# A change to a kernel

A Trainium2 kernel in raw Bass. Each change is traced through the code before it is run; then its result is given, and at the end why.

## The inputs

From the reference program:

~~~python
kernel_name = 'mk_dlrm_tower_d1_rec_r8_851d7a'
~~~

The reference program's inputs, by name, type and shape:

~~~text
dense_ctx: float32 [2048, 16]
ids: int32 [2048, 40]
tbl_0: float32 [1000, 64]
tbl_1: float32 [12500, 64]
tbl_2: float32 [1250, 64]
tbl_3: float32 [1250, 64]
tbl_4: float32 [125000, 64]
tbl_5: float32 [12500, 64]
tbl_6: float32 [12500, 64]
tbl_7: float32 [1000, 64]
tbl_8: float32 [125000, 64]
tbl_9: float32 [12500, 64]
tbl_10: float32 [1000, 64]
tbl_11: float32 [1000, 64]
tbl_12: float32 [1000, 64]
tbl_13: float32 [125000, 64]
tbl_14: float32 [1000, 64]
tbl_15: float32 [1250, 64]
tbl_16: float32 [1250, 64]
tbl_17: float32 [12500, 64]
tbl_18: float32 [1000, 64]
tbl_19: float32 [1250, 64]
tbl_20: float32 [1000, 64]
tbl_21: float32 [1000, 64]
tbl_22: float32 [1250, 64]
tbl_23: float32 [12500, 64]
tbl_24: float32 [1250, 64]
tbl_25: float32 [12500, 64]
tbl_26: float32 [12500, 64]
tbl_27: float32 [1000, 64]
tbl_28: float32 [1250, 64]
tbl_29: float32 [1000, 64]
tbl_30: float32 [1000, 64]
tbl_31: float32 [1000, 64]
tbl_32: float32 [1000, 64]
tbl_33: float32 [1000, 64]
tbl_34: float32 [1000, 64]
tbl_35: float32 [1000, 64]
tbl_36: float32 [1000, 64]
tbl_37: float32 [1000, 64]
tbl_38: float32 [1000, 64]
tbl_39: float32 [1000, 64]
W_top1: float32 [796, 512]
b_top1: float32 [512]
W_top2: float32 [512, 256]
b_top2: float32 [256]
W_top3: float32 [256, 1]
L0_rec_param: float32 [64, 780, 64]
~~~

## The kernel

This version passes the check below.

~~~python
from contextlib import ExitStack
from itertools import product
import concourse.bass as bass
import numpy as np
from concourse import mybir
F32 = mybir.dt.float32
I32 = mybir.dt.int32
ALU = mybir.AluOpType
ACT = mybir.ActivationFunctionType
AX = mybir.AxisListType
P = 128
FIELDS = 40
E = 64
B = 2048
CH = 512
NCH = B // CH
BT = CH // P
DENSE = 16
H1, H2 = 512, 256
DUOS = FIELDS // 2
FIELD_AT = list(range(34, 40)) + list(range(34))
HOT = [0, 1, 2]
WARMING = 5
ACT_ONES = [3, 5, 9, 11, 15]
VOCAB = 1000
PIECES = 8
PIECE = VOCAB // PIECES
MOST = PIECE // 16 * 16
ROWS = 8
ROW_DUOS = [[0, 1, 2, 3], [4, 5, 6, 7]]
KEPT = ROW_DUOS[0] + ROW_DUOS[1]
HALVES = len(ROW_DUOS)
SIDE = ROWS // 2
BATCH = 4
NB = FIELDS * FIELDS // 32
NU = BATCH * NB
class Chunk:
    def __init__(self, second, dve_sums, order, pool_sums=()):
        self.samples = [(m, 0) for m in range(SIDE, DUOS)] + [(m, 1) for m in range(second, DUOS)]
        self.samples.sort()
        self.field_units = []
        for m in range(DUOS):
            done = [d for x, h in self.samples if x == m for d in ROW_DUOS[h]]
            self.field_units += [("full", m, k) for k in range(m) if k not in done]
            if m % 2:
                self.field_units.append(("diag", m - 1, m))
        self.nf = len(self.field_units) // BATCH
        self.ns = len(self.samples)
        self.dve_sums = dve_sums
        self.pool_sums = list(pool_sums)
        self.act_sums = [i for i in range(self.ns) if i not in dve_sums and i not in pool_sums]
        self.batches = []
        for n, x in enumerate(order):
            self.batches.append(("fields" if x == "f" else "samples", order[:n].count(x)))
        self.at = {x: n for n, x in enumerate(self.batches)}
        assert self.batches[-1] == ("fields", self.nf - 1) and order.count("s") == self.ns and len(order) == NB
        self.first = {}
        self.last = {}
        for u in range(NU):
            kind, x = self.batches[u // BATCH]
            used = self.field_units[BATCH * x + u % BATCH][1:] if kind == "fields" else self.samples[x][:1]
            for d in used:
                self.last[d] = u
            for d in range(max(used) + 1):
                self.first.setdefault(d, u)
        self.fgroups = -(-self.nf // 8)
        self.sgroups = -(-self.ns // 8)
        self.groups = [(kind, g) for g in range(4) for kind in ("fields", "samples")]
        self.groups = [x for x in self.groups if x[1] < (self.fgroups if x[0] == "fields" else self.sgroups)]
        ends = [("samples", self.sgroups - 1), ("fields", self.fgroups - 1)]
        self.groups = [x for x in self.groups if x not in ends] + ends
        self.group_no = {x: n for n, x in enumerate(self.groups)}
KINDS = [
    Chunk(second=16, dve_sums=[1, 5, 8, 11, 15, 18], order="ffssfffsffsfsfsffsfsffsfsfsffsfsffsfsfsffsfsffsfsf"),
    Chunk(second=14, dve_sums=[2, 5, 7, 9, 11, 14, 16, 19], order="ffsfsffsfsfsfsfsffsfsfsfsfsfsffsfsfsfsfsffsfsfsfsf"),
    Chunk(second=10, dve_sums=[0, 3, 6, 8, 9, 13, 15], order="ffssfffsssfsfsfsfsfssfsfsfsfsfsffsssfsfsfsfssfsfsf", pool_sums=[17, 19, 22, 24]),
]
KIND_OF = [0, 1, 1, 2]
CHUNKS = [KINDS[x] for x in KIND_OF]
FIELDS_BEFORE = [sum(x.nf for x in CHUNKS[:c]) for c in range(NCH)]
QUADS = BATCH // 2
SLOTS = 16
GROUP_BATCHES = SLOTS // QUADS
PER_GROUP = P // (2 * ROWS)
NG = 7
DENSE_ROW = P - DENSE
for _kind in KINDS:
    assert len(_kind.groups) == NG and 2 * ROWS * _kind.ns <= P * _kind.sgroups - DENSE
ZGROUPS_BEFORE = [sum(x.fgroups for x in CHUNKS[:c]) for c in range(NCH + 1)]
SGROUPS_BEFORE = [sum(x.sgroups for x in CHUNKS[:c]) for c in range(NCH)]
ALL_SGROUPS = [(c, g) for c in range(NCH) for g in range(CHUNKS[c].sgroups)]
SUM_PLACES = 2
RING = 3
PROD = 6
DPROD = 5
APROD = 6
POOL_PROD = 4
POOL_LATE = 10
FOLDS = 5
SLACK = 1
LAYER_BATCHES = (9, 14, 19, 24, 29, 35, 41)
RAW = 4
STAGE = 4
ZS = 9
TURN = 10
LEAD = 12
FIRST_LEAD = 4
SUM_AT = {}
for _c in range(NCH):
    for _b, (_kind, _x) in enumerate(CHUNKS[_c].batches):
        if _kind == "fields" and (_c, _x) != (NCH - 1, CHUNKS[_c].nf - 1):
            _next = CHUNKS[_c].batches[(_b + 1) % NB][0]
            SUM_AT[NU * _c + BATCH * _b + (6 if _next == "samples" else 5)] = (_c, _x)
def apart(at):
    return not any(at - 4 <= x <= at for x in SUM_AT)
AUX_AT = {}
DUO_AT = {}
_at = -TURN
for _c in range(NCH):
    _first = CHUNKS[_c].first
    _early = min(_first[_d] - TURN * _d for _d in range(DUOS))
    for _d in range(DUOS):
        _at = max(_at + TURN - 1, NU * _c + TURN * _d + _early - (LEAD if _c else FIRST_LEAD))
        _at = max(0, min(_at, NU * _c + _first[_d]))
        DUO_AT[_c, _d] = _at
        if _at < NU * _c + _first[_d] - 4:
            DUO_AT[_c, _d] = next((_at + u for u in (0, 1, -1, 2, -2, 3) if apart(_at + u)), _at)
        AUX_AT.setdefault(DUO_AT[_c, _d], []).append(("duo", _c, _d))
def clear(at):
    return not any(at - 5 < x < at + 4 for x in AUX_AT)
def place(at, use):
    AUX_AT.setdefault(next((u for u in range(at, at + 12) if clear(u)), at), []).append(use)
BACK_AT = (3, 5, 6)
for _at, _d in zip(BACK_AT, HOT):
    AUX_AT.setdefault(_at, []).append(("back", 0, _d))
LAYERS = [("h1", 0), ("h1", 1), ("h1", 2), ("h1", 3), ("h2", 0), ("h2", 1), ("y", 0)]
for _c in range(NCH - 1):
    for _b, (_x, _n) in zip(LAYER_BATCHES, LAYERS):
        place(NU * (_c + 1) + BATCH * _b, (_x, _c, _n))
REDUCE_AT = {}
ROOM = {"h1": 5, "h2": 3}
_waiting = []
for _n in range(NCH * NU):
    _c, _u = divmod(_n, NU)
    _kind, _x = CHUNKS[_c].batches[_u // BATCH]
    if _kind == "samples" and _x in CHUNKS[_c].dve_sums:
        _waiting.append((_c, _x, _u % BATCH))
    _room = (_n in SUM_AT) + sum(ROOM.get(x[0], 0) for x in AUX_AT.get(_n + 1, ()))
    if _n == NCH * NU - 1 or len(_waiting) == DPROD:
        _room = max(_room, len(_waiting) if _n == NCH * NU - 1 else 1)
    for _ in range(min(_room, len(_waiting))):
        REDUCE_AT.setdefault(_n, []).append(_waiting.pop(0))
ACT_AT = {}
_at = 0
for _c in range(NCH):
    for _i in CHUNKS[_c].act_sums:
        for _t in range(BATCH):
            _at = max(_at + 3, 4 * (NB * _c + CHUNKS[_c].at["samples", _i] + 1) + 2 * _t + SLACK)
            ACT_AT.setdefault(_at // 4, []).append((_c, _i, _t))
_last = {}
for _n, _sums in ACT_AT.items():
    for _c, _i, _t in _sums:
        _last[_c, _i // PER_GROUP] = max(_last.get((_c, _i // PER_GROUP), 0), BATCH * _n + 6)
for _n, _sums in REDUCE_AT.items():
    for _c, _i, _t in _sums:
        _last[_c, _i // PER_GROUP] = max(_last.get((_c, _i // PER_GROUP), 0), _n + 4)
for _i in CHUNKS[-1].pool_sums:
    _x = NCH - 1, _i // PER_GROUP
    _last[_x] = max(_last.get(_x, 0), NU * (NCH - 1) + BATCH * CHUNKS[-1].at["samples", _i] + 3 + POOL_LATE)
for _c, _g in sorted(_last):
    if (_c, _g) != (NCH - 1, CHUNKS[-1].sgroups - 1):
        place(_last[_c, _g], ("turn", _c, _g))
AUX = [x for at in sorted(AUX_AT) for x in AUX_AT[at]]
AUX_NO = {x: n for n, x in enumerate(AUX)}
PLACE = {}
FREED = {}
_until = []
for _c in range(NCH):
    for _d in range(0, DUOS, 2):
        _free = [n for n, last in enumerate(_until) if last + RING + 1 < DUO_AT[_c, _d]]
        _n = _free[0] if _free else len(_until)
        FREED[_c, _d] = _until[_n] if _free else None
        _until[_n : _n + 1] = [NU * _c + max(CHUNKS[_c].last[_d], CHUNKS[_c].last[_d + 1])]
        PLACE[_c, _d], PLACE[_c, _d + 1] = 2 * _n, 2 * _n + 1
PLACES = 2 * len(_until)
GATHERS = [(_c, _d) for _c in range(NCH) for _d in range(DUOS) if _c or _d not in HOT]
STAGED = [x for x in GATHERS if x[1] not in KEPT]
def pair_index(r, c):
    return r * (2 * FIELDS - 1 - r) // 2 + c - r - 1
def fm_mlp_kernel(nc, dense_t, ids_t, hot_ids, tables, param_b, W1g, b1t, W2t, b2t, W3t, out):
    out_v = out.rearrange("(a n) o -> a (n o)", n=CH)
    with ExitStack() as ctx:
        def sb(name, shape, dt=F32):
            return ctx.enter_context(nc.sbuf_tensor(name, shape, dt))
        def sem(name):
            return ctx.enter_context(nc.semaphore(name))
        ident = sb("ident", [P, P])
        sel = sb("sel", [P, 62])
        idx = sb("idx", [P, NCH, FIELDS, BT], I32)
        kept = sb("kept", [P, 2, HALVES, BT, SIDE * P])
        stage = sb("stage", [P, STAGE, BT, P])
        emb = sb("emb", [P, PLACES, CH])
        raw = sb("raw", [P, RAW, BATCH * P])
        prod = sb("prod", [P, PROD, 2, CH])
        act_prod = sb("act_prod", [P, APROD, 2, CH])
        dve_prod = sb("dve_prod", [P, DPROD, 2, CH])
        sums = sb("sums", [P, BT, SUM_PLACES * P])
        z = sb("z", [P, ZS, CH])
        W1 = sb("W1", [P, NG, H1])
        W2 = sb("W2", [P, H1 // P, H2])
        W3 = sb("W3", [P, H2 // P])
        b1 = sb("b1", [P, H1 // P])
        b2 = sb("b2", [P, H2 // P])
        h1 = sb("h1", [P, H1 // P, CH])
        h2 = sb("h2", [P, H2 // P, CH])
        y_out = h1[0:1, 0, :]
        codes = sb("codes", [P, PIECES])
        less = sb("less", [P, PIECES])
        ring = ctx.enter_context(nc.psum_tensor("ring", [P, RING, 2, CH], F32))
        z_ps = ctx.enter_context(nc.psum_tensor("z_ps", [P, CH], F32))
        aux = ctx.enter_context(nc.psum_tensor("aux", [P, CH], F32))
        first_idx_loaded = sem("first_idx_loaded")
        idx_loaded = sem("idx_loaded")
        ids_loaded = sem("ids_loaded")
        ids_cast = sem("ids_cast")
        ids_zero = sem("ids_zero")
        rows_made = sem("rows_made")
        ids_spread = sem("ids_spread")
        hot_loaded = [sem(f"hot_loaded{i}") for i in range(len(HOT))]
        codes_made = sem("codes_made")
        codes_negated = sem("codes_negated")
        dve_ones = sem("dve_ones")
        act_ones = sem("act_ones")
        act_offs = sem("act_offs")
        act_ids_copied = sem("act_ids_copied")
        hot_used = sem("hot_used")
        consts_loaded = sem("consts_loaded")
        next_W1_loaded = sem("next_W1_loaded")
        consts_made = sem("consts_made")
        ident_zero = sem("ident_zero")
        sel_zero = sem("sel_zero")
        sums_zero = sem("sums_zero")
        pool_waited = sem("pool_waited")
        kept_gathered = [[sem(f"kept_gathered{i}_{j}") for j in range(len(KEPT))] for i in range(2)]
        stage_gathered = [sem(f"stage_gathered{i}") for i in range(STAGE)]
        raw_loaded = [sem(f"raw_loaded{i}") for i in range(RAW)]
        unit_ready = sem("unit_ready")
        prod_done = sem("prod_done")
        act_reduced = sem("act_reduced")
        dve_reduced = sem("dve_reduced")
        pool_folded = sem("pool_folded")
        pool_reduced = sem("pool_reduced")
        group_summed = sem("group_summed")
        z_saved = sem("z_saved")
        dense_loaded = sem("dense_loaded")
        aux_ready = sem("aux_ready")
        aux_saved = sem("aux_saved")
        tail_ready = sem("tail_ready")
        tail_saved = sem("tail_saved")
        stored = sem("stored")
        def staged(c, d):
            if d in KEPT:
                half, at = divmod(KEPT.index(d), SIDE)
                return kept[:, c % 2, half, :, P * at : P * at + P], kept_gathered[c % 2][KEPT.index(d)], (
                    c // 2 - (d in HOT and c % 2 == 0)
                )
            n = STAGED.index((c, d))
            return stage[:, n % STAGE, :, :], stage_gathered[n % STAGE], n // STAGE
        def hot_table(j, side):
            at = j * 2 * CH + side * PIECES * E
            return act_prod.rearrange("p a b n -> p (a b n)")[0:PIECE, at : at + PIECES * E]
        def hot_side(side):
            return slice(E * side, E * side + len(HOT))
        hot_ids_i = h1.bitcast(I32)[:, 2, :]
        hot_ids_f = h1[:, 3, :]
        hot_rows = h1[:, 0, :].rearrange("p (j n) -> p j n", n=P)
        def act_ids(j):
            return dve_prod[0:PIECE, j, 1, :]
        def act_tmp(n):
            return dve_prod[0:PIECE, n % 2, 0, :]
        def spread_id(j, side):
            return ring[:, j, side, :]
        def one_hot(side, k):
            return (kept[0:PIECE, 1, k // BT, k % BT, :], z[0:PIECE, k, :])[side]
        def z_place(c, kind, g):
            return (NG * c + CHUNKS[c].group_no[kind, g]) % ZS
        def z_tenant(c, kind, g):
            return (NG * c + CHUNKS[c].group_no[kind, g] - ZS) // NG
        def sampled(c, i, t):
            if i in CHUNKS[c].pool_sums:
                return BT * CHUNKS[c].pool_sums.index(i) + t
            if i in CHUNKS[c].dve_sums:
                return BT * (sum(len(x.dve_sums) for x in CHUNKS[:c]) + CHUNKS[c].dve_sums.index(i)) + t
            return BT * (sum(len(x.act_sums) for x in CHUNKS[:c]) + CHUNKS[c].act_sums.index(i)) + t
        def dve_group_end(c, g):
            mine = sum(1 for i in CHUNKS[c].dve_sums if i < PER_GROUP * (g + 1))
            return BT * (sum(len(x.dve_sums) for x in CHUNKS[:c]) + mine)
        def act_group_end(c, g):
            mine = sum(1 for i in CHUNKS[c].act_sums if i < PER_GROUP * (g + 1))
            return BT * (sum(len(x.act_sums) for x in CHUNKS[:c]) + mine)
        def pool_group_end(c, g):
            return BT * sum(1 for i in CHUNKS[c].pool_sums if i < PER_GROUP * (g + 1))
        def pool_prod(n):
            half, t = divmod(n % POOL_PROD, 2)
            return kept[:, NCH % 2, half, 2 * t : 2 * t + 2, :]
        def field_prod(c, j, t):
            return prod[:, (BATCH * (FIELDS_BEFORE[c] + j) + t) % PROD, :, :]
        def sums_place(c, g):
            return P * ((SGROUPS_BEFORE[c] + g) % SUM_PLACES)
        def sums_of(c, i):
            at = sums_place(c, i // PER_GROUP) + 2 * ROWS * (i % PER_GROUP)
            return slice(at, at + 2 * ROWS)
        def sums_tenant(c, i):
            n = SGROUPS_BEFORE[c] + i // PER_GROUP - SUM_PLACES
            return ALL_SGROUPS[n] if n >= 0 else None
        def h1_bank(m):
            return ring[:, (NCH * NU - RING + m // 2) % RING, m % 2, :]
        def h2_bank(m):
            return ring[:, (NCH * NU - 1) % RING, m, :]
        block = ctx.enter_context(nc.Block())
        @block.sync
        def _(sp):
            def load_weights(n):
                if n >= RAW:
                    sp.wait_ge(unit_ready, BATCH * (n - RAW + 1))
                sp.dma_start(raw[:, n % RAW, :], param_b[NB * KIND_OF[n // NB] + n % NB]).then_inc(raw_loaded[n % RAW], 16)
            def load_dense(c):
                tenant = z_tenant(c, "samples", CHUNKS[c].sgroups - 1)
                if tenant >= 0:
                    sp.wait_ge(aux_ready, AUX_NO["h1", tenant, H1 // P - 1] + 1)
                else:
                    sp.wait_ge(aux_ready, AUX_NO["duo", 0, HOT[-1]] + 1)
                sp.dma_start(
                    z[DENSE_ROW:, z_place(c, "samples", CHUNKS[c].sgroups - 1), :], dense_t[:, CH * c : CH * c + CH]
                ).then_inc(dense_loaded, 16)
            sp.dma_start(idx[:, 0, :, :], ids_t[:, 0, :, :]).then_inc(first_idx_loaded, 16)
            for side in range(2):
                sp.dma_start(hot_ids_i[hot_side(side)], hot_ids[side]).then_inc(ids_loaded, 16)
            for j, d in enumerate(HOT):
                for side in range(2):
                    whole = tables[2 * d + side].rearrange("(p k) e -> p (k e)", k=PIECES)
                    for at, to in ((0, MOST), (MOST, PIECE)):
                        sp.dma_start(hot_table(j, side)[at:to], whole[at:to]).then_inc(hot_loaded[j], 16)
            for n in range(RAW):
                load_weights(n)
            sp.dma_start(idx[:, 1:, :, :], ids_t[:, 1:, :, :]).then_inc(idx_loaded, 16)
            for n in range(RAW, 3 * RAW):
                load_weights(n)
            sp.dma_start(b1[:], b1t).then_inc(consts_loaded, 16)
            sp.dma_start(b2[:], b2t).then_inc(consts_loaded, 16)
            sp.dma_start(W3[:], W3t).then_inc(consts_loaded, 16)
            sp.dma_start(W1[:], W1g[0]).then_inc(consts_loaded, 16)
            sp.dma_start(W2[:], W2t).then_inc(consts_loaded, 16)
            for n in range(3 * RAW, NCH * NB):
                load_weights(n)
                if n % NB == LAYER_BATCHES[-1]:
                    load_dense(n // NB)
                c = n // NB - 1
                if n % NB == LAYER_BATCHES[-1] and c >= 0 and KIND_OF[c] != KIND_OF[c + 1]:
                    sp.wait_ge(aux_ready, AUX_NO["h1", c, H1 // P - 1] + 1)
                    sp.dma_start(W1[:], W1g[KIND_OF[c + 1]]).then_inc(next_W1_loaded, 16)
        @block.gpsimd
        def _(pool):
            pool.memset(ident[:], 0.0).then_inc(ident_zero, 1)
            pool.wait_ge(ident_zero, 1)
            pool.affine_select(
                out=ident[:], in_=ident[:], compare_op=ALU.not_equal, fill=1.0, base=0, pattern=[[-1, P]],
                channel_multiplier=1,
            ).then_inc(consts_made, 1)
            pool.iota(
                codes[:], pattern=[[1, PIECES]], base=0, channel_multiplier=PIECES, allow_small_or_imprecise_dtypes=True
            ).then_inc(codes_made, 1)
            pool.wait_ge(first_idx_loaded, 16)
            pool.sem_inc(pool_waited, 1)
            for n, (c, d) in enumerate(GATHERS):
                to, landed, times = staged(c, d)
                if n == DUOS - len(HOT):
                    pool.wait_ge(idx_loaded, 16)
                    pool.wait_ge(aux_ready, AUX_NO["duo", 0, HOT[-1]] + 1)
                if d in KEPT:
                    if c >= 2:
                        pool.wait_ge(prod_done, NU * (c - 2) + BATCH * (CHUNKS[c - 2].at["samples", CHUNKS[c - 2].ns - 1] + 1))
                elif STAGED.index((c, d)) >= STAGE:
                    tenant = STAGED[STAGED.index((c, d)) - STAGE]
                    pool.wait_ge(aux_ready, AUX_NO["duo", tenant[0], tenant[1]] + 1)
                for i, (f, t) in enumerate(product((2 * d, 2 * d + 1), range(BT))):
                    if n and i == (0 if c else 1):
                        _, landed_last, times_last = staged(*GATHERS[n - 1])
                        pool.wait_ge(landed_last, 16 * 2 * BT * (times_last + 1))
                        pool.sem_inc(pool_waited, 1)
                    pool.indirect_dma_start(
                        to[:, t, E * (f % 2) : E * (f % 2) + E], None, tables[f],
                        bass.IndirectOffsetOnAxis(ap=idx[:, c, f, t : t + 1], axis=0),
                    ).then_inc(landed, 16)
            for n, (i, t) in enumerate(product(CHUNKS[NCH - 1].pool_sums, range(BT))):
                c = NCH - 1
                pool.wait_ge(aux_ready, AUX_NO["turn", sums_tenant(c, i)[0], sums_tenant(c, i)[1]] + 1)
                pool.wait_ge(prod_done, NU * c + BATCH * CHUNKS[c].at["samples", i] + t + 1)
                part = pool_prod(n).rearrange("p a (j e) -> p (a j) e", e=E)
                half = E // 2
                for fold in range(FOLDS):
                    pool.tensor_tensor(
                        part[:, :, :half], part[:, :, :half], part[:, :, half : 2 * half], ALU.add
                    ).then_inc(pool_folded, 1)
                    pool.wait_ge(pool_folded, FOLDS * n + fold + 1)
                    half //= 2
                pool.tensor_tensor(sums[:, t, sums_of(c, i)], part[:, :, 0], part[:, :, 1], ALU.add).then_inc(
                    pool_reduced, 1
                )
        @block.scalar
        def _(act):
            def save_aux(kind, c, n):
                act.wait_ge(aux_ready, AUX_NO[kind, c, n] + 1)
                if kind == "duo":
                    if n % 2 == 0 and FREED[c, n] is not None:
                        act.wait_ge(prod_done, FREED[c, n] + 1)
                    act.activation(emb[:, PLACE[c, n], :], aux[:], ACT.Copy).then_inc(aux_saved, 1)
                elif kind == "back":
                    act.activation(staged(c, n)[0], aux.rearrange("p (t n) -> p t n", n=P), ACT.Copy).then_inc(aux_saved, 1)
                elif kind == "turn":
                    if z_tenant(c, "samples", n) >= 0:
                        act.wait_ge(aux_ready, AUX_NO["h1", z_tenant(c, "samples", n), H1 // P - 1] + 1)
                    rows = DENSE_ROW if n == CHUNKS[c].sgroups - 1 else P
                    act.activation(z[0:rows, z_place(c, "samples", n), :], aux[0:rows, :], ACT.Copy).then_inc(aux_saved, 1)
                elif kind == "h1":
                    if (c, n) == (0, 0):
                        act.wait_ge(consts_loaded, 16 * 5)
                    elif n == 0:
                        act.wait_ge(stored, 16 * c)
                    act.activation(h1[:, n, :], aux[:], ACT.Relu, bias=b1[:, n : n + 1]).then_inc(aux_saved, 1)
                elif kind == "h2":
                    act.activation(h2[:, n, :], aux[:], ACT.Relu, bias=b2[:, n : n + 1]).then_inc(aux_saved, 1)
                else:
                    act.activation(y_out, aux[0:1, :], ACT.Copy).then_inc(aux_saved, 1)
                    act.wait_ge(aux_saved, AUX_NO[kind, c, n] + 1)
                    act.dma_start(out_v[c : c + 1, :], y_out).then_inc(stored, 16)
            def save_z(c, g):
                act.wait_ge(group_summed, ZGROUPS_BEFORE[c] + g + 1)
                if z_tenant(c, "fields", g) >= 0:
                    act.wait_ge(aux_ready, AUX_NO["h1", z_tenant(c, "fields", g), H1 // P - 1] + 1)
                act.activation(z[:, z_place(c, "fields", g), :], z_ps[:], ACT.Copy).then_inc(z_saved, 1)
            def reduce(c, i, t):
                tenant = sums_tenant(c, i)
                if tenant is None:
                    act.wait_ge(sums_zero, 1)
                else:
                    act.wait_ge(aux_ready, AUX_NO["turn", tenant[0], tenant[1]] + 1)
                act.wait_ge(prod_done, NU * c + BATCH * CHUNKS[c].at["samples", i] + t + 1)
                for j in range(2 * ROWS):
                    at = E * (j % ROWS)
                    part = act_prod[:, sampled(c, i, t) % APROD, j // ROWS, at : at + E]
                    at = sums_of(c, i).start + j
                    op = act.activation(part, part, ACT.Copy, accum_out=sums[:, t, at : at + 1])
                op.then_inc(act_reduced, 1)
            for j in range(len(HOT)):
                act.wait_ge(ids_spread, 2 * j + 2)
                act.activation(act_ids(j), spread_id(j, 1)[0:PIECE], ACT.Copy).then_inc(act_ids_copied, 1)
            act.wait_ge(act_ids_copied, len(HOT))
            act.wait_ge(codes_negated, 1)
            for n in range(len(HOT) * len(ACT_ONES) + 1):
                if n < len(HOT) * len(ACT_ONES):
                    j, m = divmod(n, len(ACT_ONES))
                    k = ACT_ONES[m] // 2
                    if n >= 2:
                        act.wait_ge(act_ones, n - 1)
                    act.activation(act_tmp(n), act_ids(j), ACT.Abs, bias=less[0:PIECE, k : k + 1]).then_inc(act_offs, 1)
                if n == 0:
                    continue
                j, m = divmod(n - 1, len(ACT_ONES))
                i = ACT_ONES[m]
                if j and i == 2 * PIECES - 1:
                    act.wait_ge(aux_ready, AUX_NO["duo", 0, HOT[j - 1]] + 1)
                elif j:
                    act.wait_ge(hot_used, (2 * PIECES - 1) * (j - 1) + i + 1)
                act.wait_ge(act_offs, n)
                act.activation(one_hot(1, i // 2), act_tmp(n - 1), ACT.Relu, bias=1.0, scale=-1.0).then_inc(act_ones, 1)
                if j and m == 0:
                    save_aux("duo", 0, HOT[j - 1])
            for n in range(NCH * NB):
                for x in ACT_AT.get(n, ()):
                    reduce(*x)
                for u in range(BATCH * n, BATCH * n + BATCH):
                    for kind, c, i in AUX_AT.get(u, ()):
                        if (kind, c) != ("duo", 0) or i not in HOT[:-1]:
                            save_aux(kind, c, i)
                    if u in SUM_AT:
                        c, j = SUM_AT[u]
                        if j % GROUP_BATCHES == GROUP_BATCHES - 1 or j == CHUNKS[c].nf - 1:
                            save_z(c, j // GROUP_BATCHES)
            last = NCH - 1
            for n in range(NCH * NB, max(ACT_AT) + 1):
                for x in ACT_AT.get(n, ()):
                    reduce(*x)
            save_z(last, CHUNKS[last].fgroups - 1)
            act.wait_ge(tail_ready, 1)
            act.wait_ge(stored, 16 * last)
            act.activation(
                z[0:DENSE_ROW, z_place(last, "samples", CHUNKS[last].sgroups - 1), :], aux[0:DENSE_ROW, :], ACT.Copy
            ).then_inc(tail_saved, 1)
            for m in range(H1 // P):
                act.wait_ge(tail_ready, 1 + m + 1)
                act.activation(h1[:, m, :], h1_bank(m), ACT.Relu, bias=b1[:, m : m + 1]).then_inc(
                    tail_saved, 1
                )
            for m in range(H2 // P):
                act.wait_ge(tail_ready, 1 + H1 // P + m + 1)
                act.activation(h2[:, m, :], h2_bank(m), ACT.Relu, bias=b2[:, m : m + 1]).then_inc(tail_saved, 1)
            act.wait_ge(tail_ready, 1 + H1 // P + H2 // P + 1)
            act.activation(y_out, aux[0:1, :], ACT.Copy).then_inc(tail_saved, 1)
            act.wait_ge(tail_saved, 1 + H1 // P + H2 // P + 1)
            act.dma_start(out_v[last : last + 1, :], y_out).then_inc(stored, 16)
            act.wait_ge(stored, 16 * NCH)
        @block.vector
        def _(dve):
            def reduce(c, i, t):
                tenant = sums_tenant(c, i)
                if tenant is None:
                    dve.wait_ge(sums_zero, 1)
                else:
                    dve.wait_ge(aux_ready, AUX_NO["turn", tenant[0], tenant[1]] + 1)
                dve.wait_ge(prod_done, NU * c + BATCH * CHUNKS[c].at["samples", i] + t + 1)
                made = dve_prod[:, sampled(c, i, t) % DPROD, :, :].rearrange("p a (j e) -> p (a j) e", e=E)
                dve.tensor_reduce(sums[:, t, sums_of(c, i)], made, AX.X, ALU.add).then_inc(dve_reduced, 1)
            dve.memset(hot_ids_f, 0.0).then_inc(ids_zero, 1)
            dve.wait_ge(consts_made, 1)
            for side in range(2):
                rows = slice(E * side, E * side + E)
                dve.tensor_copy(
                    hot_rows[rows], ident[rows, E * side : E * side + BT].unsqueeze(2).to_broadcast([E, BT, P])
                ).then_inc(rows_made, 1)
            dve.wait_ge(ids_zero, 1)
            dve.wait_ge(ids_loaded, 16 * 2)
            for side in range(2):
                dve.tensor_copy(hot_ids_f[hot_side(side)], hot_ids_i[hot_side(side)]).then_inc(ids_cast, 1)
            dve.memset(sel[:], 0.0).then_inc(sel_zero, 1)
            dve.wait_ge(sel_zero, 1)
            dve.memset(sel[0:E, 30:31], 1.0).then_inc(consts_made, 1)
            dve.memset(sel[E:P, 31:32], 1.0).then_inc(consts_made, 1)
            dve.wait_ge(codes_made, 1)
            dve.tensor_scalar(less[:], codes[:], -1.0, None, ALU.mult).then_inc(codes_negated, 1)
            for j in range(len(HOT)):
                for k, side in product(range(PIECES), range(2)):
                    i = 2 * k + side
                    if i in ACT_ONES:
                        continue
                    if j and i == 2 * PIECES - 1:
                        dve.wait_ge(aux_ready, AUX_NO["duo", 0, HOT[j - 1]] + 1)
                    elif j:
                        dve.wait_ge(hot_used, (2 * PIECES - 1) * (j - 1) + i + 1)
                    if k == 0 and side == 0:
                        dve.wait_ge(ids_spread, 2 * j + 1)
                    elif k == 0:
                        dve.wait_ge(act_ids_copied, j + 1)
                    dve.tensor_scalar(
                        one_hot(side, k), spread_id(j, side)[0:PIECE], codes[0:PIECE, k : k + 1], None, ALU.is_equal
                    ).then_inc(dve_ones, 1)
            dve.memset(sums[:], 0.0).then_inc(sums_zero, 1)
            for n in range(NCH * NU):
                c, u = divmod(n, NU)
                kind, x = CHUNKS[c].batches[u // BATCH]
                t = u % BATCH
                dve.wait_ge(unit_ready, n + 1)
                if kind == "fields":
                    shape, m, k = CHUNKS[c].field_units[BATCH * x + t]
                    if shape == "full":
                        by = emb[:, PLACE[c, k] : PLACE[c, k] + 1, :].to_broadcast([P, 2, CH])
                    else:
                        by = emb[:, PLACE[c, m] : PLACE[c, m] + 2, :]
                    to = field_prod(c, x, t)
                else:
                    by = kept[:, c % 2, CHUNKS[c].samples[x][1], t : t + 1, :].to_broadcast([P, 2, CH])
                    if (c, x, t) == (0, 0, 0):
                        dve.wait_ge(aux_saved, AUX_NO["back", 0, HOT[-1]] + 1)
                    made = sampled(c, x, t)
                    if x in CHUNKS[c].act_sums:
                        if made >= APROD:
                            dve.wait_ge(act_reduced, made - APROD + 1)
                        to = act_prod[:, made % APROD, :, :]
                    elif x in CHUNKS[c].pool_sums:
                        if made >= POOL_PROD:
                            dve.wait_ge(pool_reduced, made - POOL_PROD + 1)
                        to = pool_prod(made)
                    else:
                        if made >= DPROD:
                            dve.wait_ge(dve_reduced, made - DPROD + 1)
                        to = dve_prod[:, made % DPROD, :, :]
                dve.tensor_tensor(to, ring[:, n % RING, :, :], by, ALU.mult).then_inc(prod_done, 1)
                for x in REDUCE_AT.get(n, ()):
                    reduce(*x)
        @block.tensor
        def _(pe):
            def layer1(to, c, m, groups):
                for g in groups:
                    mm = pe.matmul(
                        to, W1[:, g, P * m : P * m + P], z[:, (NG * c + g) % ZS, :], start=(g == 0), stop=(g == NG - 1)
                    )
                return mm
            def layer2(to, m, groups):
                for g in groups:
                    mm = pe.matmul(
                        to, W2[:, g, P * m : P * m + P], h1[:, g, :], start=(g == 0), stop=(g == H1 // P - 1)
                    )
                return mm
            def layer3(to, groups):
                for g in groups:
                    mm = pe.matmul(to, W3[:, g : g + 1], h2[:, g, :], start=(g == 0), stop=(g == H2 // P - 1))
                return mm
            def turn_sums(c, g):
                pe.wait_ge(act_reduced, act_group_end(c, g))
                pe.wait_ge(dve_reduced, dve_group_end(c, g))
                if pool_group_end(c, g):
                    pe.wait_ge(pool_reduced, pool_group_end(c, g))
                for t in range(BT):
                    mm = pe.transpose(aux[:, P * t : P * t + P], sums[:, t, sums_place(c, g) : sums_place(c, g) + P], ident[:])
                return mm
            def spare_bank(kind, c, n):
                no = AUX_NO[kind, c, n]
                if no:
                    pe.wait_ge(aux_saved, no)
                if kind == "duo" and c == 0 and n in HOT:
                    j = HOT.index(n)
                    pe.wait_ge(hot_loaded[j], 16 * 4)
                    for k, side in product(range(PIECES), range(2)):
                        i = 2 * k + side
                        if i in ACT_ONES:
                            pe.wait_ge(act_ones, len(ACT_ONES) * j + ACT_ONES.index(i) + 1)
                        else:
                            before = sum(1 for x in ACT_ONES if x < i)
                            pe.wait_ge(dve_ones, (2 * PIECES - len(ACT_ONES)) * j + i - before + 1)
                        mm = pe.matmul(
                            aux[E * side : E * side + E, :], hot_table(j, side)[:, E * k : E * k + E],
                            one_hot(side, k), start=(k == 0), stop=(k == PIECES - 1),
                        )
                        if (k, side) != (PIECES - 1, 1):
                            mm.then_inc(hot_used, 1)
                elif kind == "duo":
                    source, landed, times = staged(c, n)
                    pe.wait_ge(landed, 16 * 2 * BT * (times + 1))
                    for t in range(BT):
                        mm = pe.transpose(aux[:, P * t : P * t + P], source[:, t, :], ident[:])
                elif kind == "back":
                    for t in range(BT):
                        mm = pe.transpose(
                            aux[:, P * t : P * t + P], emb[:, PLACE[c, n], P * t : P * t + P], ident[:]
                        )
                elif kind == "turn":
                    mm = turn_sums(c, n)
                elif kind == "h1":
                    if n == 0:
                        pe.wait_ge(consts_loaded, 16 * 5)
                        pe.wait_ge(dense_loaded, 16 * (c + 1))
                        if KIND_OF[c]:
                            pe.wait_ge(next_W1_loaded, 16 * KIND_OF[c])
                    mm = layer1(aux[:], c, n, range(NG))
                elif kind == "h2":
                    mm = layer2(aux[:], n, range(H1 // P))
                else:
                    mm = layer3(aux[0:1, :], range(H2 // P))
                mm.then_inc(aux_ready, 1)
            def make_unit(n):
                c, u = divmod(n, NU)
                kind, x = CHUNKS[c].batches[u // BATCH]
                t = u % BATCH
                at = n // BATCH
                if t == 0:
                    pe.wait_ge(raw_loaded[at % RAW], 16 * (at // RAW + 1))
                newest = max([d for d in range(DUOS) if CHUNKS[c].first[d] == u], default=0)
                if newest:
                    pe.wait_ge(aux_saved, AUX_NO["duo", c, newest] + 1)
                if n >= RING:
                    pe.wait_ge(prod_done, n - RING + 1)
                if kind == "fields":
                    shape, m, k = CHUNKS[c].field_units[BATCH * x + t]
                    odd = m if shape == "full" else k
                    w = raw[:, at % RAW, P * t : P * t + P]
                    pe.matmul(ring[:, n % RING, 0, :], w[0:E], emb[0:E, PLACE[c, m], :], start=True, stop=True)
                    pe.matmul(
                        ring[:, n % RING, 1, :], w[E:P], emb[E:P, PLACE[c, odd], :], start=True, stop=True
                    ).then_inc(unit_ready, 1)
                else:
                    columns = emb[:, PLACE[c, CHUNKS[c].samples[x][0]], P * t : P * t + P]
                    pe.matmul(ring[:, n % RING, 0, :], columns[0:E], raw[0:E, at % RAW, :], start=True, stop=True)
                    pe.matmul(
                        ring[:, n % RING, 1, :], columns[E:P], raw[E:P, at % RAW, :], start=True, stop=True
                    ).then_inc(unit_ready, 1)
            def sum_batch(c, j):
                pe.wait_ge(prod_done, NU * c + BATCH * (CHUNKS[c].at["fields", j] + 1))
                g = j // GROUP_BATCHES
                if j % GROUP_BATCHES == 0 and c + g:
                    pe.wait_ge(z_saved, ZGROUPS_BEFORE[c] + g)
                for i in range(QUADS):
                    slot = (QUADS * j + i) % SLOTS
                    for q in range(4):
                        mm = pe.matmul(
                            z_ps[32 * q : 32 * q + 32, :], sel[:, 30 - 2 * slot : 62 - 2 * slot],
                            field_prod(c, j, 2 * i + q // 2)[:, q % 2, :],
                            start=(slot == 0), stop=(slot == SLOTS - 1 or (j == CHUNKS[c].nf - 1 and i == QUADS - 1)),
                        )
                if j % GROUP_BATCHES == GROUP_BATCHES - 1 or j == CHUNKS[c].nf - 1:
                    mm.then_inc(group_summed, 1)
            pe.wait_ge(consts_made, 1)
            for _ in range(WARMING):
                pe.matmul(aux[:, 0:P], ident[:], ident[:], start=True, stop=True)
            pe.wait_ge(rows_made, 2)
            pe.wait_ge(ids_cast, 2)
            for j, side in product(range(len(HOT)), range(2)):
                half = slice(E * side, E * side + E)
                pe.matmul(
                    spread_id(j, side), hot_rows[half, j, :], hot_ids_f[half], start=True, stop=True
                ).then_inc(ids_spread, 1)
            pe.wait_ge(consts_made, 3)
            for n in range(NCH * NU):
                for kind, c, i in AUX_AT.get(n, ()):
                    spare_bank(kind, c, i)
                make_unit(n)
                if n in SUM_AT:
                    sum_batch(*SUM_AT[n])
            last = NCH - 1
            pe.wait_ge(z_saved, ZGROUPS_BEFORE[NCH] - 1)
            pe.wait_ge(aux_saved, len(AUX))
            if KIND_OF[last]:
                pe.wait_ge(next_W1_loaded, 16 * KIND_OF[last])
            for m in range(H1 // P - 1):
                if m == 0:
                    pe.wait_ge(prod_done, NCH * NU - 2)
                elif m == 1:
                    sum_batch(last, CHUNKS[last].nf - 1)
                layer1(h1_bank(m), last, m, range(NG - 2))
            turn_sums(last, CHUNKS[last].sgroups - 1).then_inc(tail_ready, 1)
            m = H1 // P - 1
            layer1(h1_bank(m), last, m, range(NG - 2))
            pe.wait_ge(tail_saved, 1)
            pe.wait_ge(dense_loaded, 16 * NCH)
            for m in range(H1 // P):
                layer1(h1_bank(m), last, m, range(NG - 2, NG)).then_inc(tail_ready, 1)
            for m in range(H2 // P):
                if m == 0:
                    for g in range(H1 // P):
                        pe.wait_ge(tail_saved, 1 + g + 1)
                        mm = layer2(h2_bank(m), m, [g])
                else:
                    mm = layer2(h2_bank(m), m, range(H1 // P))
                mm.then_inc(tail_ready, 1)
            for g in range(H2 // P):
                pe.wait_ge(tail_saved, 1 + H1 // P + g + 1)
                mm = layer3(aux[0:1, :], [g])
            mm.then_inc(tail_ready, 1)
def kernel(**inputs):
    import concourse.bacc as bacc
    from concourse.bass_utils import run_bass_kernel_spmd
    nc = bacc.Bacc("TRN2", target_bir_lowering=False, num_devices=1)
    W = {k: np.asarray(v) for k, v in inputs.items()}
    param = W["L0_rec_param"]
    param_b = np.zeros((len(KINDS), NB, 2, E, BATCH, 2, E), param.dtype)
    W1g = np.zeros((len(KINDS), P, NG, H1), W["W_top1"].dtype)
    def pair(r, c):
        a, b = FIELD_AT[r], FIELD_AT[c]
        return pair_index(min(a, b), max(a, b))
    def of_pair(r, c):
        w = param[:, pair(r, c)]
        return w if FIELD_AT[r] < FIELD_AT[c] else w.T
    for n, b in product(range(len(KINDS)), range(NB)):
        kind, x = KINDS[n].batches[b]
        for i, side in product(range(BATCH), range(2)):
            if kind == "samples":
                for h in range(2):
                    m, half = KINDS[n].samples[x]
                    r, c = 2 * ROW_DUOS[half][i] + h, 2 * m + side
                    param_b[n, b, side, :, i, h] = of_pair(r, c)
                    g, row = divmod(2 * ROWS * x + ROWS * side + 2 * i + h, P)
                    W1g[n, row, KINDS[n].group_no["samples", g]] = W["W_top1"][pair(r, c)]
                continue
            shape, m, k = KINDS[n].field_units[BATCH * x + i]
            q, j = divmod(2 * (BATCH * x + i) + side, 4)
            g, slot = divmod(q, SLOTS)
            for h in range(2):
                row = 32 * j + 2 * slot + h
                if shape == "full":
                    r, c = 2 * k + h, 2 * m + side
                    param_b[n, b, side, :, i, h] = of_pair(r, c)
                elif side == 0 and h == 1:
                    r, c = 2 * m, 2 * m + 1
                    param_b[n, b, side, :, i, h] = of_pair(r, c).T
                elif side == 1 and h == 0:
                    r, c = 2 * k, 2 * k + 1
                    param_b[n, b, side, :, i, h] = of_pair(r, c)
                else:
                    continue
                W1g[n, row, KINDS[n].group_no["fields", g]] = W["W_top1"][pair(r, c)]
    for n, chunk in enumerate(KINDS):
        W1g[n, DENSE_ROW:, chunk.group_no["samples", chunk.sgroups - 1]] = W["W_top1"][-DENSE:]
    ids = W["ids"][:, FIELD_AT]
    hot_fields = [2 * d + side for d in HOT for side in range(2)]
    arrays = {
        "dense_t": np.ascontiguousarray(W["dense_ctx"].T),
        "ids_t": np.ascontiguousarray(ids.reshape(NCH, BT, P, FIELDS).transpose(2, 0, 3, 1)),
        "hot_ids": np.ascontiguousarray(ids[:CH, hot_fields].reshape(CH, len(HOT), 2).transpose(2, 1, 0)),
        "param_b": param_b.reshape(len(KINDS) * NB, P, BATCH * P),
        "W1g": W1g,
        "b1t": np.ascontiguousarray(W["b_top1"].reshape(H1 // P, P).T),
        "W2t": np.ascontiguousarray(W["W_top2"].reshape(H1 // P, P, H2).transpose(1, 0, 2)),
        "b2t": np.ascontiguousarray(W["b_top2"].reshape(H2 // P, P).T),
        "W3t": np.ascontiguousarray(W["W_top3"].reshape(H2 // P, P).T),
    }
    for f in range(FIELDS):
        arrays[f"tbl_{f}"] = np.ascontiguousarray(W[f"tbl_{f}"])
    ap = {
        name: nc.dram_tensor(name, a.shape, mybir.dt.from_np(a.dtype), kind="ExternalInput").ap()
        for name, a in arrays.items()
    }
    out = nc.dram_tensor("out", (B, 1), F32, kind="ExternalOutput").ap()
    tables = [ap[f"tbl_{f}"] for f in FIELD_AT]
    fm_mlp_kernel(
        nc, ap["dense_t"], ap["ids_t"], ap["hot_ids"], tables, ap["param_b"], ap["W1g"], ap["b1t"], ap["W2t"],
        ap["b2t"], ap["W3t"], out,
    )
    r = run_bass_kernel_spmd(nc, [arrays], core_ids=[0])
    return r.results[0]["out"]
~~~

## The check

Each version is built for the chip and then run in the instruction-level simulator with its race detector on. The run must end, and the outputs must be finite and agree with the reference within bounds. A version can fail by a data race, a semaphore race, a deadlock, NaN or inf, wrong values, a read of memory that it has not written, or a refusal by the build. The simulator fills memory that was never written with NaN and refuses most reads of bytes that still belong to an earlier tile.

## Change 1, to the kernel above

~~~diff
--- before.py
+++ after.py
@@ -171,6 +171,13 @@
     if (_c, _g) != (NCH - 1, CHUNKS[-1].sgroups - 1):
         place(_last[_c, _g], ("turn", _c, _g))
 AUX = [x for at in sorted(AUX_AT) for x in AUX_AT[at]]
+WITHIN = {}
+for _at, _uses in AUX_AT.items():
+    _kind, _c, _d = _uses[0]
+    if len(_uses) == 1 and _kind == "duo" and (_c or _d not in HOT) and _at < NU * _c + CHUNKS[_c].first[_d]:
+        if _at in (NU * _c + x for x in CHUNKS[_c].first.values()):
+            continue
+        WITHIN[_at] = _c, _d
 AUX_NO = {x: n for n, x in enumerate(AUX)}
 PLACE = {}
 FREED = {}
@@ -657,6 +664,13 @@
                 else:
                     mm = layer3(aux[0:1, :], range(H2 // P))
                 mm.then_inc(aux_ready, 1)
+            def turn_half(c, d, side):
+                source, _, _ = staged(c, d)
+                rows = slice(E * side, E * side + E)
+                for t in range(BT):
+                    at = P * t + E * side
+                    mm = pe.transpose(aux[:, at : at + E], source[rows, t, :], ident[rows, rows])
+                return mm
             def make_unit(n):
                 c, u = divmod(n, NU)
                 kind, x = CHUNKS[c].batches[u // BATCH]
@@ -672,17 +686,26 @@
                 if kind == "fields":
                     shape, m, k = CHUNKS[c].field_units[BATCH * x + t]
                     odd = m if shape == "full" else k
-                    w = raw[:, at % RAW, P * t : P * t + P]
-                    pe.matmul(ring[:, n % RING, 0, :], w[0:E], emb[0:E, PLACE[c, m], :], start=True, stop=True)
-                    pe.matmul(
-                        ring[:, n % RING, 1, :], w[E:P], emb[E:P, PLACE[c, odd], :], start=True, stop=True
-                    ).then_inc(unit_ready, 1)
+                    fixed = [raw[E * i : E * i + E, at % RAW, P * t : P * t + P] for i in range(2)]
+                    moved = [emb[E * i : E * i + E, PLACE[c, d], :] for i, d in enumerate((m, odd))]
                 else:
-                    columns = emb[:, PLACE[c, CHUNKS[c].samples[x][0]], P * t : P * t + P]
-                    pe.matmul(ring[:, n % RING, 0, :], columns[0:E], raw[0:E, at % RAW, :], start=True, stop=True)
-                    pe.matmul(
-                        ring[:, n % RING, 1, :], columns[E:P], raw[E:P, at % RAW, :], start=True, stop=True
-                    ).then_inc(unit_ready, 1)
+                    d = CHUNKS[c].samples[x][0]
+                    fixed = [emb[E * i : E * i + E, PLACE[c, d], P * t : P * t + P] for i in range(2)]
+                    moved = [raw[E * i : E * i + E, at % RAW, :] for i in range(2)]
+                banks = [ring[:, n % RING, i, :] for i in range(2)]
+                if n not in WITHIN:
+                    pe.matmul(banks[0], fixed[0], moved[0], start=True, stop=True)
+                    pe.matmul(banks[1], fixed[1], moved[1], start=True, stop=True).then_inc(unit_ready, 1)
+                    return
+                duo = WITHIN[n]
+                if AUX_NO[("duo",) + duo]:
+                    pe.wait_ge(aux_saved, AUX_NO[("duo",) + duo])
+                _, landed, times = staged(*duo)
+                pe.wait_ge(landed, 16 * 2 * BT * (times + 1))
+                pe.matmul(banks[1], fixed[1], moved[1], start=True, stop=True)
+                turn_half(*duo, 0)
+                pe.matmul(banks[0], fixed[0], moved[0], start=True, stop=True).then_inc(unit_ready, 1)
+                turn_half(*duo, 1).then_inc(aux_ready, 1)
             def sum_batch(c, j):
                 pe.wait_ge(prod_done, NU * c + BATCH * (CHUNKS[c].at["fields", j] + 1))
                 g = j // GROUP_BATCHES
@@ -711,7 +734,8 @@
             pe.wait_ge(consts_made, 3)
             for n in range(NCH * NU):
                 for kind, c, i in AUX_AT.get(n, ()):
-                    spare_bank(kind, c, i)
+                    if n not in WITHIN:
+                        spare_bank(kind, c, i)
                 make_unit(n)
                 if n in SUM_AT:
                     sum_batch(*SUM_AT[n])
~~~

### Trace

1. The diff, hunk by hunk.
- Hunk 1: builds `WITHIN`, the units `_at` whose only aux use is a gathered "duo", placed before the duo's first use and not on any `first` unit of the duo's own chunk. `AUX` and `AUX_NO` are unchanged.
- Hunk 2: adds `turn_half(c, d, side)`, four PE transposes from `source[rows, t, :]` (`kept` or `stage`) with `ident[rows, rows]` into `aux[:, at : at + E]`, `at = P * t + E * side`.
- Hunk 3: rewrites `make_unit` with `fixed`, `moved`, `banks`. For `n in WITHIN` it waits on `aux_saved` and `landed`, then issues matmul into ring bank 1, half 0, matmul into ring bank 0 with `unit_ready`, half 1 with `aux_ready`.
- Hunk 4: skips `spare_bank` for `n in WITHIN`.

2. Is `WITHIN` empty? `DUO_AT` is about `NU * _c + TURN * _d + _early - LEAD`, and `_early` is the minimum of `first[d] - TURN * d`. So for chunks 1 to 3 the duo normally lands 12 or more units before `first[d]`, unless the spacing term `_at + TURN - 1` pushes it later. `place` avoids units near existing entries through `clear`, so most duo entries stand alone. Only 20 `first` values per chunk are excluded among 200 units. The new path is taken many times.

3. The ordinary path of `make_unit`. Fields: `fixed[0] = raw[0:64, at % RAW, P*t : P*t+P]` equals the old `w[0:E]`, `moved[0] = emb[0:64, PLACE[c, m], :]`, and `moved[1]` uses `odd`. Samples: `fixed[i]` is the old `columns` half and `moved[i]` the old `raw` half. The comprehension variable `d` in `enumerate((m, odd))` is local to the comprehension. The operands and the increment match the old code.

4. Shapes and values of `turn_half`. Old form: `aux[:, P*t : P*t+P]` = transpose of `source[:, t, :]`, a [128, 128] block of 128 samples by 2×64 features. So `aux[f, 128t + s] = source[s, t, f]`.
- Side 0: input `source[0:64, t, :]` is [64, 128], its transpose is [128, 64], and it is written at columns 128t to 128t+63. That gives samples 0 to 63.
- Side 1: input `source[64:128, t, :]`, written at columns 128t+64 to 128t+127, giving samples 64 to 127.
- For t = 0, 1, 3: side 0 columns 0-63, 128-191, 384-447; side 1 columns 64-127, 192-255, 448-511.
All 512 columns are written once, and `ident[64:128, 64:128]` is a 64×64 identity. The values equal the old ones, and nothing accumulates, so cleared written-bits do no harm.

5. Legality of the new operands. Both SBUF operands of a transpose start on the same partition, 0 or 64, and the output starts on PSUM partition 0. The Trainium skill, "TensorE: Matmul & The Clock Gate", gives the row tile by the start partition of the SBUF operands, at 0/32/64/96. Half 0 is therefore row tile 0 and half 1 is row tile 64. Both are legal positions, fp32 into fp32 PSUM. A refusal does not follow from these lines.

6. Waits that went with the skipped `spare_bank`. It held `pe.wait_ge(aux_saved, no)` and `pe.wait_ge(landed, 16 * 2 * BT * (times + 1))`, which is 128 × (times + 1). Both are repeated in the new path, and `mm.then_inc(aux_ready, 1)` moves to the last transpose of half 1. A `WITHIN` unit has a single use, so `aux_ready` still rises in `AUX` order, once per entry. The counts awaited by the scalar, sync and GpSimd queues keep their meaning.

7. Can the reordering close a wait cycle? Before, `aux_ready` for the duo came ahead of the waits of unit n. Now it comes after `raw_loaded`, `prod_done >= n - RING + 1` and the `newest` wait.
- `newest` is 0 at these units, because `_at` is on no `first` value of that chunk; when `_at` lies in the previous chunk's range, `newest` names an earlier `AUX` entry, already incremented.
- `raw_loaded` depends on `unit_ready` of older batches, and on sync waits for earlier `aux_ready` values: `load_dense` and the W1 reload follow batch 41 and name "h1" entries placed near batch 24.
- `prod_done` up to unit n−3 needs `act_reduced` of products six places older. The scalar queue reaches `save_aux` of unit n only after the reductions of batch `n // 4`, and older sums are scheduled before that point.
No cycle appears from these lines.

8. The source buffer and the reader of `aux`. The gather that reuses a `stage` slot waits on `aux_ready >= AUX_NO["duo", tenant] + 1`, and the scalar copy into `emb` waits on the same value. The increment sits on the last transpose, and matmuls complete in program order, so both halves are done. `unit_ready` sits on the bank 0 matmul, issued after the bank 1 matmul, so the vector multiply sees both banks. These two orders hold.

9. The two halves and the `aux` bank. `aux` is `[P, CH]` fp32, 512 × 4 = 2048 bytes per partition, one bank. The PE sequence of a `WITHIN` unit is:
- matmul, rows 64-127, into `ring[:, n % 3, 1, :]`;
- four transposes, rows 0-63, into `aux`, partitions 0-127;
- matmul, rows 0-63, into `ring[:, n % 3, 0, :]`;
- four transposes, rows 64-127, into `aux`, partitions 0-127.
Half 0 and half 1 write the same bank and the same four quadrants from different row tiles. Does anything order them? No `wait_ge` stands between `turn_half(*duo, 0)` and `turn_half(*duo, 1)`, and half 0 carries no increment. The Trainium skill, "PSUM — Partial Sum Buffer", states that different row tiles cannot access one bank at the same time, that software has to synchronise them, and that disjoint columns do not avoid a collision.

10. Does the middle matmul close it? It runs on row tile 0, behind half 0, and streams 512 columns into another bank. Its `then_inc(unit_ready, 1)` is awaited by the vector queue alone, never by PE. Matmuls of distinct row groups run concurrently, starting a few nanoseconds apart, so start order does not make half 1 wait for half 0 to drain. The middle matmul may space the two in time on the chip, but it is no semaphore edge. The old pairs of row tiles wrote separate banks, `ring[..., 0, :]` and `ring[..., 1, :]`, and the old transposes used all 128 rows; the hot matmuls into `aux` share one row range. This pairing is new.

11. Later neighbours. The next writer of `aux` waits on `aux_saved`, which follows `aux_ready`, so no further clash arises across units. No memory is added.

12. Weighing. Values, coverage, counts and waits trace correctly, so wrong values, unwritten reads and deadlock rank low. A refusal of the half-height transpose is possible but unsupported. The one open fault is the pair of writes into the `aux` bank from row tiles 0 and 64 with no wait between them, present on every `WITHIN` unit. The version should fail as a PSUM bank conflict at the first such unit; a pass needs the middle matmul to count as ordering.

Verdict before the run: it fails with a data race (chance of passing: 36 in 100).

### Result

The version failed with a data race.

~~~text
PsumBankConflict: PSUM bank conflict (core 0): PE WRITE(aux) and the earlier PE WRITE(aux) both use PSUM bank 7, partitions 0-31, and nothing orders them: the earlier instruction is PE instruction #258 and engine PE is only synchronized with PE instructions through #249. PSUM collision: two Tensor Engine matmuls from different row tiles (stationary operands at SBUF partitions 0 and 64, tiling mode 64x128) write the same PSUM bank quadrant (partitions 0-127 and 0-127) without ordering. The PE array runs different row tiles of one tiling mode concurrently; on trn2 this is NRT error 1004 (PSUM_COLLISION) at 4 or more fp32 columns per matmul and silently wrong sums at 1-2 columns.
Prior Instruction I-10066 :  PE Matmult out=[dt.float32@aux_set+384:[[512, 128], [1, 64]]] in=[dt.float32@ident_set:[[128, 64], [1, 64]], dt.float32@stage_set+1920:[[2048, 64], [1, 128]]] start_tensor_calc=True stop_tensor_calc=True is_transpose=True tile_size=(64, 128) tile_position=(0, 0) 
Current Instruction I-10068 :  PE Matmult out=[dt.float32@aux_set+64:[[512, 128], [1, 64]]] in=[dt.float32@ident_set+8256:[[128, 64], [1, 64]], dt.float32@stage_set+132608:[[2048, 64], [1, 128]]] start_tensor_calc=True stop_tensor_calc=True is_transpose=True tile_size=(64, 128) tile_position=(64, 0) 
~~~

## Trying a fix

Steps 9 and 10 found this fault. I-10066 is the t = 3 transpose of half 0 (`aux` + 384, tile position 0); I-10068 is the t = 0 transpose of half 1 (`aux` + 64, tile position 64). Both write bank 7, while PE is synchronized only through #249.

~~~diff
--- before.py
+++ after.py
@@ -706,4 +706,5 @@
                 turn_half(*duo, 0)
                 pe.matmul(banks[0], fixed[0], moved[0], start=True, stop=True).then_inc(unit_ready, 1)
+                pe.wait_ge(unit_ready, n + 1)
                 turn_half(*duo, 1).then_inc(aux_ready, 1)
             def sum_batch(c, j):
~~~

Each unit raises `unit_ready` once, so n + 1 is reached only when the bank 0 matmul of unit n completes. That matmul follows half 0 on the same row tile, and matmuls complete in program order, so half 1 starts after half 0. Only PE raises the count, and no increment comes between that matmul and the wait, so the wait brings no cycle or semaphore race. The remaining risk is a conflict or wait cycle that the first fault hid. Chance of passing: 88 in 100.

The patched version passed the check.

The pass confirms that a PE wait between the halves clears the conflict; the patched version was not run on a chip. The patch cures the fault, but adds more order than needed: half 1 has to wait for half 0 alone, and now waits for the `banks[0]` matmul too, so the overlap of that matmul with half 1 is given up. The interleaving of `WITHIN` stays. No other place needs the same mend: the ring pairs write separate banks.

## Why change 1 failed

The deciding rule is in the Trainium skill, "PSUM — Partial Sum Buffer": different row tiles must not access one bank at once, and software has to synchronise them. In the passing kernel each gathered duo's transpose spanned all 128 rows, so queue order sufficed.

On a chip this pairing is the collision that the skill reports as error 1004. Whether the 512-column matmul between the halves spaces them apart is not run.

The trace in hindsight. The verdict before the run was right, and steps 9 and 10 decided it.

Step 10 is false in "awaited by the vector queue alone": the sync queue also waits on it, `sp.wait_ge(unit_ready, BATCH * (n - RAW + 1))`. Step 7 is too broad in saying that `load_dense` names "h1" entries: `load_dense(0)` has no tenant and waits on `AUX_NO["duo", 0, HOT[-1]] + 1`, an entry still earlier, so its conclusion stands.

Step 7's absence of a cycle was argued without running the schedule tables. The patched version's pass supports it, and step 4's values. The runs settle that the half-height transposes build and that the middle matmul, with no PE wait behind it, gives no ordering; the same matmul's `unit_ready` does give it once PE waits on it.

To carry over. When a change puts matmuls or transposes on different row tiles, as by splitting a full-height one into halves, check whether two of them write the same PSUM bank and quadrants. If they do, in one tiling mode, look for an increment on the first, or on a later matmul that completes after it, and a PE wait before the second that follows that increment, directly or through another engine, or for an explicit PE drain between the two, since disjoint columns or a matmul in between do not order them.
